# A change to a kernel

A Trainium2 kernel in raw Bass. Each change is traced through the code before it is run; then its result is given, and at the end why.

## The inputs

The reference program's inputs, by name, type and shape:

~~~text
x: float32 [4, 512, 128]
ctx_1024: float32 [4, 77, 128]
mask_1x1xSxS2_bk1: bool [1, 1, 512, 77]
g_xattn: float32 [2]
g_ffn: float32 [2]
L0_xattn_W_b: float32 [1, 128, 128]
L0_ffn_clip_x: float32 [1]
L0_ffn_clip_down: float32 [1]
L0_ffn_w_gate: float32 [352, 128]
L0_ffn_w_up: float32 [352, 128]
L0_ffn_w_down: float32 [128, 352]
L1_xattn_W_q: float32 [128, 128]
L1_xattn_W_k: float32 [128, 128]
L1_xattn_W_v: float32 [128, 128]
L1_xattn_W_o: float32 [128, 128]
L1_ffn_wqkv: float32 [24, 128]
L1_ffn_w1: float32 [8, 704, 128]
L1_ffn_w2: float32 [8, 128, 352]
~~~

## The kernel

This version passes the check below. Parts that the changes do not touch are left out, as marked.

~~~python
from contextlib import ExitStack
import numpy as np
import concourse.bass as bass
from concourse import mybir
F32, BF16, I8, I32, U32, U8 = (mybir.dt.float32, mybir.dt.bfloat16, mybir.dt.int8, mybir.dt.int32,
                               mybir.dt.uint32, mybir.dt.uint8)
ALU = mybir.AluOpType
ACT = mybir.ActivationFunctionType
AX = mybir.AxisListType
P = 128
EPS = 1e-5
QMAX = 127.0
# ... lines 13 to 15 left out
RSQRT_SEED = float(0x5F3759DF)
def flamingo_kernel(nc, x, ctx_rows, ctxT, mask, scal, wbT, w_gate, w_up, w_down,
                    wqT, wkT, wvT, woT, wqkvT, w1T, w2T, out):
    NB, S, D = x.shape
    KS = ctx_rows.shape[1]
    TB = S // P
    NT = NB * TB
    F = w_gate.shape[0]
    FC = [(c * P, min(P, F - c * P)) for c in range((F + P - 1) // P)]
    NF = len(FC)
    E = w1T.shape[0]
    H, DH = 16, 8
    HG = 32 // DH
    GC = HG * KS
    NG = H // HG
    HK = H * KS
    THIRD = (GC + 2) // 3
    HCH = [(g * GC + t * THIRD, min(THIRD, GC - t * THIRD)) for t in range(3) for g in range(NG)]
    HEADS = [(c0 // KS, (c0 + n - 1) // KS) for c0, n in HCH]
    NCH = len(HCH)
    HU = H // 2 * KS
    TOK = NB * S
    TILES_E = TOK // P
    NULL = E * TILES_E
# ... lines 40 to 45 stand in the diff
    KROWS = KM + KS
    HS = S // 2
    TR = NCH // NG
    NOWHERE = 2 * TOK
    tbl = nc.dram_tensor("expert_rows", ((NULL + 1) * P, ROW), F32, kind="Internal").ap()
    planes = nc.dram_tensor("expert_out", (2 * TOK, D), F32, kind="Internal").ap()
    ctx = ExitStack()
    with ctx:
        def sb(name, shape, dt=F32):
            return ctx.enter_context(nc.sbuf_tensor(name, shape, dt))
        def sem(name):
            return ctx.enter_context(nc.semaphore(name))
        duo = ctx.enter_context(nc.psum_tensor("duo", [P, 2, 512], F32))
# ... lines 59 to 67 stand in the diff
        ident = sb("ident", [P, P]); identb = sb("identb", [P, P], BF16)
        before = sb("before", [P, P], BF16); onesb = sb("onesb", [P, P], BF16); onesf = sb("onesf", [P, P])
        headof = sb("headof", [P, H]); tiny = sb("tiny", [P, 1]); headsel = sb("headsel", [P, HG])
        iota8 = sb("iota8", [P, TB, E])
        region = sb("region", [P, TB, E])
        tokid = sb("tokid", [P, 2, NT], I32)
# ... lines 74 to 80 stand in the diff
        winv = sb("winv", [P, 2 * NF + 1]); wq8 = sb("wq8", [P, 2 * NF, D], I8); wqb = sb("wqb", [P, 2 * NF, D], BF16)
        wguT = sb("wguT", [P, 2 * NF, P], BF16)
        wd = sb("wd", [P, F]); wd8 = sb("wd8", [P, F], I8); wdb = sb("wdb", [P, F], BF16)
        wdT = sb("wdT", [P, NF, P], BF16)
        wdrow = sb("wdrow", [P, P]); wdmul = sb("wdmul", [P, P])
        amx = sb("amx", [P, NB]); am1 = sb("am1", [P, 2]); amr = sb("amr", [1, 2])
        qs = sb("qs", [P, 2]); qi = sb("qi", [P, 2]); gus = sb("gus", [P, 2 * NF]); sdn = sb("sdn", [P, 1])
        h2T = sb("h2T", [P, NB, S]); h8 = sb("h8", [P, NB, S], I8); hb = sb("hb", [P, NB, S], BF16)
        sil = sb("sil", [P, 2, S]); amh = sb("amh", [P, NB, NF])
        NH = NB * NF * S
        space = sb("space", [P, max(NH + NH // 2 + NH // 4, 2 * NCH * S)])
        def part(at, words, pattern, dt=F32, **dims):
            v = space[:, at:at + words]
            return (v if dt == F32 else v.bitcast(dt)).rearrange(f"p ({pattern}) -> p {pattern}", **dims)
        hid = part(0, NH, "b c s", b=NB, c=NF)
        hidb = part(NH, NH // 2, "b c s", BF16, b=NB, c=NF)
        hid8 = part(NH + NH // 2, NH // 4, "b c s", I8, b=NB, c=NF)
# ... lines 98 to 111 stand in the diff
        LAP = NF * P - F
        F0 = [0, P, F - P]
        w1r = sb("w1r", [P, RING, 2 * F])
        w2_s = sb("w2_s", [P, E * NF * D])
        pay = sb("pay", [P, 2, 2, TB, ROW])
        mix = sb("mix", [P, TB, 3 * E]); qk = sb("qk", [P, TB, E, E]); qkm = sb("qkm", [P, TB, E])
        qks = sb("qks", [P, TB, E]); qkr = sb("qkr", [P, TB, E]); qkn = sb("qkn", [P, TB, E]); lg = sb("lg", [P, TB, E])
        top = sb("top", [P, TB, 8]); topi = sb("topi", [P, TB, 8], U32); topf = sb("topf", [P, TB, 2])
        oh = sb("oh", [P, 2, TB, E]); ohs = sb("ohs", [P, TB, E], BF16); prior = sb("prior", [P, NT + 1, E])
# ... lines 121 to 128 left out
        rowi = sb("rowi", [1, NTILE], I32); expi = sb("expi", [1, NTILE], I32)
        w2at = sb("w2at", [1, NTILE], I32)
# ... lines 131 to 133 left out
            used[0] += n
            names = "abcd"[:len(shape)]
            return part(used[0] - n, n, " ".join(names), **dict(zip(names, shape)))
        mpay, my, mhT = reuse(RING, ROW), reuse(RING, D), reuse(2, P)
# ... lines 138 to 153 stand in the diff
            sem(n) for n in ("am_ready", "amT_psum", "amr_ready", "amb_psum", "qscale_ready"))
        h8_ready, hb_ready, gu_psum, sil_ready, hid_ready = (
            sem(n) for n in ("h8_ready", "hb_ready", "gu_psum", "sil_ready", "hid_ready"))
        hid8_ready, hidb_ready, dn_psum, dn_ready = sem("hid8_ready"), sem("hidb_ready"), sem("dn_psum"), sem("dn_ready")
        q_psum, q_ready = sem("q_psum"), sem("q_ready")
        sC_psum, max_ready, split_ready, comb_psum, combT_ready, mneg_copied, pick_made = (
            sem(n) for n in ("sC_psum", "max_ready", "split_ready", "comb_psum", "combT_ready", "mneg_copied", "pick_made"))
        sT_psum, pT_ready, pv_psum, e_gate = sem("sT_psum"), sem("pT_ready"), sem("pv_psum"), sem("e_gate")
        ln_ready, rE_ready, oT_ready, wo_psum, xC_ready = (
            sem(n) for n in ("ln_ready", "rE_ready", "oT_ready", "wo_psum", "xC_ready"))
        mix_psum, qkm_ready, qke_ready, gd_ready, ge_ready, ohs_ready, rank_psum, slot_ready = (
            sem(n) for n in ("mix_psum", "qkm_ready", "qke_ready", "gd_ready", "ge_ready", "ohs_ready", "rank_psum", "slot_ready"))
        pay2_ready, mix_read, rank_read = sem("pay2_ready"), sem("mix_read"), sem("rank_read")
        blank_ready, tbl_blank, rows_sent = sem("blank_ready"), sem("tbl_blank"), [sem("rows_sent0"), sem("rows_sent1")]
        cnt_psum, turns_ready = sem("cnt_psum"), sem("turns_ready")
        e_load = [sem(f"e_load{i}") for i in range(RING)]
        e_scat = [sem(f"e_scat{i}") for i in range(RING)]
        e_hT_psum, e_hT, e_w1, e_sil, e_hid, e_w2, e_y = (
            sem(n) for n in ("e_hT_psum", "e_hT", "e_w1", "e_sil", "e_hid", "e_w2", "e_y"))
        lap_zero = sem("lap_zero")
        w1_load = [sem(f"w1_load{i}") for i in range(RING)]
        y_load = [sem("y_load0"), sem("y_load1")]
        out_ready, out_sent = sem("out_ready"), sem("out_sent")
# ... lines 177 to 186 left out
        quad_no = {q: n for n, q in enumerate(quads)}
        pairs = [wide[:, 0:2, :], wide[:, 2:4, :], duo[:]]
        def pair(kind, b, k, i):
            return pairs[(2 * quad_no[kind, b, k] + i) % 3]
        def emptied(place):
            kind, b, k = quads[place // 2]
            if kind == "max":
                return max_ready, 2 * (TB * b + k) + place % 2 + 1
# ... lines 195 to 200 stand in the diff
            return xs[:, b * TB:(b + 1) * TB, :]
# ... lines 202 to 213 stand in the diff
            sp.dma_start(wd[:], w_down).then_inc(ld_wb, 16)
            for t, w in ((wqT_s, wqT), (wkT_s, wkT), (wvT_s, wvT), (woT_s, woT), (wqkv_s, wqkvT)):
                sp.dma_start(t[:], w).then_inc(ld_wc, 16)
            sp.dma_start(msk[:], mask.rearrange("(j p) k -> p j k", p=P)).then_inc(ld_wc, 16)
            sp.wait_ge(va_ready, 1)
            sp.wait_ge(vblk_zero, 1)
            for c, (c0, n) in enumerate(HCH):
                for hd in range(HEADS[c][0], HEADS[c][1] + 1):
                    a, z = max(c0, hd * KS), min(c0 + n, (hd + 1) * KS)
                    l = hd % HG
                    sp.dma_start(vblk[a - c0:z - c0, c, :, l * DH:(l + 1) * DH],
                                 va[a - hd * KS:z - hd * KS, :, hd * DH:(hd + 1) * DH]).then_inc(vblk_ready, 16)
            w2v = w2_s[:].rearrange("p (e c d) -> p e c d", e=E, c=NF)
            for c, (f0, n) in enumerate(FC):
                sp.dma_start(w2v[P - n:P, :, c, :], w2T[:, f0:f0 + n, :].rearrange("e f d -> f e d")).then_inc(ld_exp, 16)
            def numbers(of, i, n, most):
                _, vs = nc.values_load_multi_w_load_instructions(
# ... lines 231 to 233 left out
            def load_w1(e, j):
                sp.dma_start(w1r[:, j, :], w1T[bass.ds(e, 1), :, :].rearrange("e d f -> d (e f)")).then_inc(w1_load[j], 16)
            def load_x(r, j):
                sp.dma_start(mpay[:, j, :], tbl[bass.ds(r, P), :]).then_inc(e_load[j], 16)
            sp.wait_ge(turns_ready, 1)
# ... lines 239 to 241 left out
            for k in range(2):
                sp.wait_ge(rows_sent[k], 16 * NT)
# ... lines 244 to 248 left out
            def next_loads(i, j, k, e, r):
                sp.wait_ge(e_w1, i - RING + 1)
                load_w1(e, j)
                sp.wait_ge(e_scat[j], 16 * k)
# ... lines 253 to 261 left out
            for j in range(RING):
                sp.wait_ge(e_scat[j], 16 * len(range(j, NTILE, RING)))
            for b in range(NB):
                if b >= 2:
                    sp.wait_ge(out_ready, b - 1)
                for k in range(2):
                    sp.dma_start(yb[:, b % 2, :, k, :], pl_v[k, b]).then_inc(y_load[b % 2], 16)
            for b in range(NB):
                sp.wait_ge(out_ready, b + 1)
                sp.dma_start(out_v[b], xb(b)).then_inc(out_sent, 16)
            sp.wait_ge(out_sent, 16 * NB)
        @block.gpsimd
        def _(pool):
            n_chain = [0]
            def link(ins):
                n_chain[0] += 1
                ins.then_inc(pool_chain, 1)
                pool.wait_ge(pool_chain, n_chain[0])
            link(pool.memset(ident[:], 0.0))
            link(pool.affine_select(out=ident[:], in_=ident[:], compare_op=ALU.not_equal, fill=1.0, base=0,
                                    pattern=[[-1, P]], channel_multiplier=1))
            pool.tensor_copy(identb[:], ident[:]).then_inc(ident_made, 1)
            pool.wait_ge(ident_made, 1)
            pool.memset(wgu[FC[-1][1]:, NF - 1::NF, :], 1.0).then_inc(pads_made, 1)
# ... lines 286 to 288 left out
            link(pool.affine_select(out=before[:], in_=onesf[:], compare_op=ALU.is_gt, fill=0.0, base=0,
                                    pattern=[[1, P]], channel_multiplier=-1))
            for t, p_, c_, n_ in ((headof, 1, -DH, H),):
                link(pool.memset(t[:], 1.0))
                link(pool.affine_select(out=t[:], in_=t[:], compare_op=ALU.is_ge, fill=0.0, base=0,
                                        pattern=[[c_, n_]], channel_multiplier=p_))
                link(pool.affine_select(out=t[:], in_=t[:], compare_op=ALU.is_ge, fill=0.0, base=DH - 1,
                                        pattern=[[-c_, n_]], channel_multiplier=-p_))
# ... lines 297 to 302 stand in the diff
                n = ((NULL + 1) // 3 + 2) // 3
# ... lines 304 to 348 stand in the diff
                pool.wait_ge(pay2_ready, b + 1)
                for j in range(TB):
                    for k in range(2):
                        t = b * TB + j
# ... lines 353 to 357 left out
            def scatter(i, j):
                pool.wait_ge(e_y, i + 1)
                pool.indirect_dma_start(planes, bass.IndirectOffsetOnAxis(ap=mpay[:, j, D:D + 1].bitcast(I32), axis=0),
                                        my[:, j, :], None, bounds_check=last_row, oob_is_err=False).then_inc(e_scat[j], 16)
            last_row = pool.to_reg(NOWHERE - 1)
            for i in range(NTILE):
                scatter(i, i % RING)
        @block.scalar
        def _(act):
# ... lines 367 to 397 stand in the diff
                act.activation(hb[:, b, :], h8[:, b, :], ACT.Copy).then_inc(hb_ready, 1)
            for u in range(NB * NF):
                c, n = u % NF, FC[u % NF][1]
                act.wait_ge(gu_psum, u + 1)
                if u >= 2:
                    act.wait_ge(hid_ready, u - 1)
                act.activation(sil[0:n, u % 2, :], wide[0:n, 2 * (u % 2), :], ACT.Silu, scale=gus[0:n, c:c + 1]).then_inc(sil_ready, 1)
            for b in range(NB):
                act.wait_ge(hid8_ready, b + 1)
                for c, (_, n) in enumerate(FC):
                    act.activation(hidb[0:n, b, c, :], hid8[0:n, b, c, :], ACT.Copy).then_inc(hidb_ready, 1)
            def copy_q(b):
                act.wait_ge(q_psum, b + 1)
                act.activation(qT[:, b, :], bank[1][:], ACT.Copy).then_inc(q_ready, 1)
# ... lines 412 to 414 left out
            def copy_comb(b):
                act.wait_ge(comb_psum, b + 1)
                act.activation(combT[0:KROWS, b % 2, :], bank[0][:].bitcast(BF16)[0:KROWS, 0:S], ACT.Copy).then_inc(combT_ready, 1)
            def expT(b, t, pair_no):
                if pair_no == 0:
                    act.wait_ge(sT_psum, TR * b + t + 1)
# ... lines 421 to 424 left out
                for i in range(2):
                    c = NG * t + 2 * pair_no + i
                    w = HCH[c][1]
                    act.activation(pT[0:w, (NCH * b + c) % (2 * NCH), :], pair("exp", b, t, pair_no)[0:w, i, :], ACT.Exp,
                                   scale=float(DH) ** -0.5).then_inc(pT_ready, 1)
            def recip(b, half):
# ... lines 431 to 434 left out
                act.activation(lnS[:, n % 2, :], obank(b, half)[:, HS:S], ACT.Ln, bias=tiny[:]).then_inc(ln_ready, 1)
                act.wait_ge(ln_ready, n + 1)
                act.activation(rE[:, n % 2, :], lnS[:, n % 2, :], ACT.Exp, scale=-1.0).then_inc(rE_ready, 1)
            def router(b, step):
                if step == 0:
# ... lines 440 to 443 left out
                    act.activation(pay[:, b % 2, 1, :, 0:D], pay[:, b % 2, 0, :, 0:D], ACT.Copy).then_inc(pay2_ready, 1)
                if step == 1:
                    act.wait_ge(qkm_ready, b + 1)
                    act.activation(qk[:], qk[:], ACT.Exp).then_inc(qke_ready, 1)
                if step == 2:
                    act.wait_ge(gd_ready, b + 1)
                    act.activation(ge[:], gd[:], ACT.Exp).then_inc(ge_ready, 1)
# ... lines 451 to 480 left out
            def e_copy_hT(i, p, buf=True):
# ... lines 482 to 484 left out
                act.activation(mhT[:, p, :], bank[3 * p][:, 0:P], ACT.Copy).then_inc(e_hT, 1)
# ... lines 486 to 506 left out
        def _(pe):
            def transpose_h(n, src):
                pe.wait_ge(h_ready, n + 1)
                if n >= 1:
                    pe.wait_ge(hT_ready, n)
                for j in range(TB):
# ... lines 513 to 539 stand in the diff
                    ins = pe.matmul(bank[3][:, j * P:(j + 1) * P], pTA[:, b % 2, j * P:(j + 1) * P], ctxr[:, b, :])
                ins.then_inc(oA_psum, 1)
            def weights_B():
                pe.wait_ge(wq_ready, 1)
                for c in range(2 * NF):
                    pe.transpose(wide[:, 1, :].bitcast(BF16)[:, c * P:(c + 1) * P], wqb[:, c, :], identb[:])
# ... lines 546 to 576 stand in the diff
                pe.transpose(bank[1][0:1, 320:320 + P], am1[:, k:k + 1], ident[:]).then_inc(amT_psum, 1)
                pe.wait_ge(amr_ready, k + 1)
                pe.matmul(bank[1][:, 448:449], onesf[0:1, :], amr[0:1, k:k + 1]).then_inc(amb_psum, 1)
            column_max(0)
            for u in range(NB * NF):
                b, c = divmod(u, NF)
                n = FC[c][1]
                if c == 0:
                    pe.wait_ge(hb_ready, b + 1)
                if u == 0:
                    pe.wait_ge(va_ready, 1)
                    pe.wait_ge(kT_ready, 1)
# ... lines 589 to 591 left out
                pe.matmul(wide[0:n, 2 * (u % 2) + 1, :], wguT[:, NF + c, 0:n], hb[:, b, :]).then_inc(gu_psum, 1)
# ... lines 593 to 609 left out
            def query(b):
# ... lines 611 to 613 left out
                pe.matmul(bank[1][:], wqT_s[:], hT[:, b % 2, :]).then_inc(q_psum, 1)
# ... lines 615 to 766 left out
            def places(i, n):
                _, vs = nc.values_load_multi_w_load_instructions(
# ... lines 769 to 790 left out
            pe.wait_ge(ld_exp, 16 * NF)
            pe.wait_ge(lap_zero, 1)
# ... lines 793 to 815 left out
        def _(dve):
            n_chain = [0]
            def link(ins):
# ... lines 819 to 839 stand in the diff
                for k in range(3):
                    link(dve.tensor_tensor(t, y, y, ALU.mult))
# ... lines 842 to 849 stand in the diff
                    ins = dve.tensor_scalar(dst[:, j, :], xs[:, (n % NB) * TB + j, :],
                                            mv[:, n, j, 0:1], rstd[:, n, j:j + 1], ALU.subtract, ALU.mult)
                ins.then_inc(h_ready, 1)
# ... lines 853 to 867 stand in the diff
                link(dve.tensor_scalar(rA[:, b, :], rA[:, b, :], th[:, 0:1], None, ALU.mult))
            def A3(b):
                dve.wait_ge(oA_psum, b + 1)
                for j in range(TB):
                    t = b * TB + j
                    ins = dve.scalar_tensor_tensor(out=xs[:, t, :], in0=bank[3][:, j * P:(j + 1) * P], scalar=rA[:, b, j:j + 1],
                                                   in1=xs[:, t, :], op0=ALU.mult, op1=ALU.add)
                ins.then_inc(xA_ready, 1)
                dve.wait_ge(xA_ready, b + 1)
                stats(NB + b)
            def A4(b):
                normalise(NB + b, h[:, b % 2])
                link(dve.tensor_reduce(amx[:, b:b + 1], h[:, b % 2], AX.XY, ALU.max, apply_absolute_value=True))
            def weights_B():
                dve.wait_ge(ld_wb, 80)
                dve.wait_ge(pads_made, 1)
                dve.tensor_reduce(wam[:, 0:2 * NF], wgu[:], AX.X, ALU.max, apply_absolute_value=True)
# ... lines 885 to 937 stand in the diff
                dve.wait_ge(amT_psum, k + 1)
                dve.tensor_reduce(amr[0:1, k:k + 1], bank[1][0:1, 320:320 + P], AX.X, ALU.max).then_inc(amr_ready, 1)
                dve.wait_ge(amb_psum, k + 1)
                link(dve.tensor_scalar(qs[:, k:k + 1], bank[1][:, 448:449], sg[:, k:k + 1], 1.0 / QMAX, ALU.mult, ALU.mult))
                link(dve.reciprocal(qi[:, k:k + 1], qs[:, k:k + 1]))
            link(dve.tensor_scalar(sg[:], th[:, 4:6], 0.5, 0.5, ALU.mult, ALU.add))
            link(dve.memset(amh[:], 0.0))
            quant_scale(0, amx[:])
            link(dve.tensor_scalar(gus[:], wsc[:, 0:2 * NF], qs[:, 0:1], None, ALU.mult))
            for b in range(NB):
                dve.wait_ge(hT_ready, NB + b + 1)
                dve.tensor_scalar(h8[:, b, :], h2T[:, b, :], qi[:, 0:1], None, ALU.mult).then_inc(h8_ready, 1)
# ... lines 950 to 966 left out
            def max_of(b, j):
                dve.wait_ge(sC_psum, TB * b + j + 1)
                for i in range(2):
                    dve.tensor_reduce(mC[:, b % 2, j, i * 2 * HG:(i + 1) * 2 * HG].rearrange("p (g l) -> p g l", g=2),
                                      pair("max", b, j, i)[:, :, 0:GC].rearrange("p g (l k) -> p g l k", l=HG),
                                      AX.X, ALU.max).then_inc(max_ready, 1)
            for b in range(NB + 1):
                if b < NB:
                    dve.wait_ge(dn_psum, b + 1)
                    dve.tensor_tensor(dn[:, b % 2], bank[2 + b % 2][:].rearrange("p (j d) -> p j d", j=TB),
                                      wdmul[:, None, :].broadcast_to([P, TB, D]), ALU.mult).then_inc(dn_ready, 1)
# ... lines 978 to 1177 left out
~~~

## The check

Each version is built for the chip and then run in the instruction-level simulator with its race detector on. The run must end, and the outputs must be finite and agree with the reference within bounds. A version can fail by a data race, a semaphore race, a deadlock, NaN or inf, wrong values, a read of memory that it has not written, or a refusal by the build. The simulator fills memory that was never written with NaN and refuses most reads of bytes that still belong to an earlier tile.

## Change 1, to the kernel above

~~~diff
--- before.py
+++ after.py
@@ -40,6 +40,7 @@
     NTILE = (2 * TOK + E * (P - 1)) // P
     ROW = D + 4
     RING = 8
+    WARM = 6
     LOOPS = (NTILE - 4) // RING
     NPART = 3
     KM = NPART * H
@@ -59,9 +60,9 @@
         bank = [ctx.enter_context(nc.psum_tensor(f"bank{i}", [P, 512], F32)) for i in range(2)] + [duo[:, 0, :], duo[:, 1, :]]
         wide = ctx.enter_context(nc.psum_tensor("wide", [P, 4, 512], F32))
         xs = sb("xs", [P, NT, D])
-        st = sb("st", [P, 2, TB, 6])
+        st = sb("st", [P, NB, TB, 6])
         mv = sb("mv", [P, 4 * NB, TB, 2])
-        rv = sb("rv", [P, NB, TB]); rt = sb("rt", [P, NB, TB]); rvp = sb("rvp", [P, TB]); rtp = sb("rtp", [P, TB])
+        rv = sb("rv", [P, NB, TB]); rt = sb("rt", [P, NB, TB]); rvp = sb("rvp", [P, NB - 1, TB]); rtp = sb("rtp", [P, NB - 1, TB])
         rstd = sb("rstd", [P, 4 * NB, TB])
         h = sb("h", [P, 2, TB, D])
         hT = sb("hT", [P, 2, S])
@@ -74,7 +75,7 @@
         scl = sb("scl", [P, 6]); th = sb("th", [P, 6]); sg = sb("sg", [P, 2])
         wbT_s = sb("wbT_s", [P, P]); ctxT_s = sb("ctxT_s", [P, NB * KS]); ctxr = sb("ctxr", [KS, NB, D])
         mA = sb("mA", [P, NB * KS])
-        nmA = sb("nmA", [P, NB, TB]); pA = sb("pA", [P, 2, TB, KS])
+        nmA = sb("nmA", [P, NB, TB]); pA = sb("pA", [P, NB, TB, KS])
         sumA = sb("sumA", [P, NB, TB]); rA = sb("rA", [P, NB, TB])
         pTA = sb("pTA", [KS, 2, S])
         wgu = sb("wgu", [P, 2 * NF, D]); wam = sb("wam", [P, 2 * NF + 1]); wsc = sb("wsc", [P, 2 * NF + 1])
@@ -98,14 +99,14 @@
         pT = part(0, 2 * NCH * S, "c s", c=2 * NCH)
         dn = sb("dn", [P, 2, TB, D])
         wqT_s = sb("wqT_s", [P, P]); wkT_s = sb("wkT_s", [P, P]); wvT_s = sb("wvT_s", [P, P]); woT_s = sb("woT_s", [P, P])
-        kT = sb("kT", [P, NB * KS]); kblk = sb("kblk", [P, NB, GC])
+        kblk = sb("kblk", [P, NB, GC])
         va = sb("va", [KS, NB, D]); vblk = sb("vblk", [P, NCH, NB, HG * DH])
         msk = sb("msk", [P, TB, KS], U8); mneg = sb("mneg", [P, TB, KS], BF16)
         qT = h2T
         mC = sb("mC", [P, 2, TB, H]); mR = sb("mR", [P, TB, H])
         comb = sb("comb", [P, 2, TB, KROWS], BF16)
         combT = sb("combT", [P, 2, S], BF16)
-        pick = sb("pick", [P, H, KS], BF16)
+        pick = sb("pick", [P, H, KS], BF16); partof = sb("partof", [P, H])
         hones = sb("hones", [P, TR, HG * DH])
         lnS = sb("lnS", [P, 2, HS]); rE = sb("rE", [P, 2, HS]); rN = sb("rN", [P, 2, HS]); oT = sb("oT", [P, S])
         wqkv_s = sb("wqkv_s", [P, 3 * E])
@@ -138,16 +139,16 @@
         msil, mhidT = reuse(2, NF, P), reuse(2, NF, P)
         yb = reuse(2, TB, 2, D)
         ld_x = [sem(f"ld_x{b}") for b in range(NB)]
-        ld_ctx, ld_scal, ld_wb, ld_wc, ld_exp = sem("ld_ctx"), sem("ld_scal"), sem("ld_wb"), sem("ld_wc"), sem("ld_exp")
+        ld_ctx, ld_ctxr, ld_scal, ld_wb, ld_wc, ld_exp = sem("ld_ctx"), sem("ld_ctxr"), sem("ld_scal"), sem("ld_wb"), sem("ld_wc"), sem("ld_exp")
         ident_made, pads_made, consts_made = sem("ident_made"), sem("pads_made"), sem("consts_made")
         pool_chain, dve_chain, act_chain = sem("pool_chain"), sem("dve_chain"), sem("act_chain")
         stats_ready, rstd_ready, h_ready, hT_psum, hT_ready = (sem("stats_ready"), sem("rstd_ready"), sem("h_ready"),
                                                                sem("hT_psum"), sem("hT_ready"))
         gates_ready = sem("gates_ready")
         mA_psum, mA_ready = sem("mA_psum"), sem("mA_ready")
-        sA_psum, sA_sub, pA_ready, pTA_psum, pTA_ready, oA_psum, xA_ready = (
-            sem(n) for n in ("sA_psum", "sA_sub", "pA_ready", "pTA_psum", "pTA_ready", "oA_psum", "xA_ready"))
-        wq_ready, wT_psum, wT_ready, wdrow_psum = sem("wq_ready"), sem("wT_psum"), sem("wT_ready"), sem("wdrow_psum")
+        sA_psum, nmA_ready, pA_ready, pTA_psum, pTA_ready, oA_psum, xA_ready = (
+            sem(n) for n in ("sA_psum", "nmA_ready", "pA_ready", "pTA_psum", "pTA_ready", "oA_psum", "xA_ready"))
+        wq8_ready, wq_ready, wT_psum, wT_ready, wdrow_psum, hsel_ready = sem("wq8_ready"), sem("wq_ready"), sem("wT_psum"), sem("wT_ready"), sem("wdrow_psum"), sem("hsel_ready")
         kv_psum, kT_ready, va_ready, vblk_zero, vblk_ready, mneg_ready = (
             sem(n) for n in ("kv_psum", "kT_ready", "va_ready", "vblk_zero", "vblk_ready", "mneg_ready"))
         am_ready, amT_psum, amr_ready, amb_psum, qscale_ready = (
@@ -195,6 +196,9 @@
             return pT_ready, NG * (TR * b + k) + 2 * (place % 2 + 1)
         def obank(b, half):
             return bank[2] if b == NB - 1 and half else bank[1][:]
+        def sbank(b):
+            return wide[:, 3, :] if b % 2 else bank[1][:]
+        rsqrt_turns = [1] + [NB + b for b in range(NB - 1)] + list(range(2 * NB, 3 * NB + 2))
         def keys(t):
             return slice(THIRD * t, THIRD * t + HCH[NG * t][1])
         def xb(b):
@@ -202,12 +206,8 @@
         block = ctx.enter_context(nc.Block())
         @block.sync
         def _(sp):
-            sp.dma_start(wbT_s[:], wbT).then_inc(ld_ctx, 16)
-            sp.dma_start(ctxT_s[:], ctxT).then_inc(ld_ctx, 16)
             for b in range(NB):
                 sp.dma_start(xb(b), x_v[b]).then_inc(ld_x[b], 16)
-            sp.dma_start(scl[:], scal[None, :].broadcast_to([P, 6])).then_inc(ld_scal, 16)
-            sp.dma_start(ctxr[:], ctx_rows.rearrange("b k d -> k b d")).then_inc(ld_ctx, 16)
             for w, k in ((w_gate, 0), (w_up, NF)):
                 sp.dma_start(wgu[:, k:k + 2, :], w[0:2 * P, :].rearrange("(c p) d -> p c d", p=P)).then_inc(ld_wb, 16)
                 sp.dma_start(wgu[0:FC[-1][1], k + 2, :], w[2 * P:F, :]).then_inc(ld_wb, 16)
@@ -297,6 +297,38 @@
             link(pool.memset(tiny[:], TINY))
             pool.memset(onesb[:], 1.0).then_inc(consts_made, 1)
             pool.wait_ge(consts_made, 2)
+            pool.iota(iota8[:], [[0, TB], [1, E]], base=0, channel_multiplier=0, allow_small_or_imprecise_dtypes=True)
+            pool.iota(region[:], [[0, TB], [TILES_E * P, E]], base=0, channel_multiplier=0,
+                      allow_small_or_imprecise_dtypes=True)
+            pool.iota(tokid[:], [[TOK, 2], [P, NT]], base=0, channel_multiplier=1)
+            link(pool.memset(hones[:], 1.0))
+            hv = hones[:].rearrange("p t (l d) -> p t l d", l=HG)
+            link(pool.affine_select(out=hv, in_=hv, compare_op=ALU.is_ge, fill=0.0, base=0,
+                                    pattern=[[THIRD, TR], [-KS, HG], [0, DH]], channel_multiplier=1))
+            link(pool.affine_select(out=hv, in_=hv, compare_op=ALU.is_ge, fill=0.0, base=KS - 1,
+                                    pattern=[[-THIRD, TR], [KS, HG], [0, DH]], channel_multiplier=-1))
+            def rsqrt(n):
+                turn_ = rsqrt_turns.index(n) + 1
+                pool.wait_ge(stats_ready, turn_)
+                k = NB - 1 if n == 1 else 1
+                y, v, t = rstd[:, n:n + k, :], rvp[:, 0:k, :], rtp[:, 0:k, :]
+                link(pool.tensor_scalar(v, mv[:, n:n + k, :, 1], EPS, None, ALU.add))
+                link(pool.tensor_scalar(y.bitcast(I32), v.bitcast(I32), -0.5, RSQRT_SEED, ALU.mult, ALU.add))
+                for k in range(3):
+                    link(pool.tensor_tensor(t, y, y, ALU.mult))
+                    link(pool.tensor_tensor(t, t, v, ALU.mult))
+                    link(pool.tensor_scalar(t, t, -0.5, 1.5, ALU.mult, ALU.add))
+                    ins = pool.tensor_tensor(y, y, t, ALU.mult)
+                    if k < 2:
+                        link(ins)
+                ins.then_inc(rstd_ready, 1)
+                pool.wait_ge(rstd_ready, turn_)
+            for n in rsqrt_turns[0:NB]:
+                rsqrt(n)
+            link(pool.tensor_tensor(partof[:], ident[:, 0:H], ident[:, H:2 * H], ALU.add))
+            link(pool.tensor_tensor(partof[:], partof[:], ident[:, 2 * H:KM], ALU.add))
+            pool.tensor_tensor(pick[:], partof[:, :, None].broadcast_to([P, H, KS]),
+                               ident[:, None, KM:KROWS].broadcast_to([P, H, KS]), ALU.add).then_inc(pick_made, 1)
             link(pool.memset(blank[:], 0.0))
             link(pool.memset(blank[:, :, D:D + 1].bitcast(I32), NOWHERE))
             for k in range(3):
@@ -304,45 +336,13 @@
                 a, z = k * n, min((k + 1) * n, (NULL + 1) // 3)
                 pool.dma_start(tbl_v[:, a:z, :], blank[:].rearrange("p r c -> p (r c)")[:, None, :]
                                .broadcast_to([P, z - a, 3 * ROW])).then_inc(tbl_blank, 16)
-            pool.memset(vblk[:], 0.0).then_inc(vblk_zero, 1)
-            pool.memset(w2_s[0:LAP, :].rearrange("p (e c d) -> p e c d", e=E, c=NF)[:, :, NF - 1, :], 0.0).then_inc(lap_zero, 1)
-            pool.iota(iota8[:], [[0, TB], [1, E]], base=0, channel_multiplier=0, allow_small_or_imprecise_dtypes=True)
-            pool.iota(region[:], [[0, TB], [TILES_E * P, E]], base=0, channel_multiplier=0,
-                      allow_small_or_imprecise_dtypes=True)
-            pool.iota(tokid[:], [[TOK, 2], [P, NT]], base=0, channel_multiplier=1)
             pool.iota(turn[:], [[1, NTILE], [0, E]], base=0, channel_multiplier=0, allow_small_or_imprecise_dtypes=True)
             pool.memset(pay[:], 0.0)
             pool.memset(prior[:, 0, :], 0.0).then_inc(consts_made, 1)
-            def rsqrt(n):
-                pool.wait_ge(stats_ready, n - 2 * NB + 1)
-                y = rstd[:, n, :]
-                link(pool.tensor_scalar(rvp[:], mv[:, n, :, 1], EPS, None, ALU.add))
-                link(pool.tensor_scalar(y.bitcast(I32), rvp[:].bitcast(I32), -0.5, RSQRT_SEED, ALU.mult, ALU.add))
-                for k in range(3):
-                    link(pool.tensor_tensor(rtp[:], y, y, ALU.mult))
-                    link(pool.tensor_tensor(rtp[:], rtp[:], rvp[:], ALU.mult))
-                    link(pool.tensor_scalar(rtp[:], rtp[:], -0.5, 1.5, ALU.mult, ALU.add))
-                    ins = pool.tensor_tensor(y, y, rtp[:], ALU.mult)
-                    if k < 2:
-                        link(ins)
-                ins.then_inc(rstd_ready, 1)
-                pool.wait_ge(rstd_ready, n - 2 * NB + 1)
-            link(pool.memset(hones[:], 1.0))
-            hv = hones[:].rearrange("p t (l d) -> p t l d", l=HG)
-            link(pool.affine_select(out=hv, in_=hv, compare_op=ALU.is_ge, fill=0.0, base=0,
-                                    pattern=[[THIRD, TR], [-KS, HG], [0, DH]], channel_multiplier=1))
-            link(pool.affine_select(out=hv, in_=hv, compare_op=ALU.is_ge, fill=0.0, base=KS - 1,
-                                    pattern=[[-THIRD, TR], [KS, HG], [0, DH]], channel_multiplier=-1))
-            link(pool.memset(pick[:], 0.0))
-            for k in range(NPART):
-                link(pool.affine_select(out=pick[:], in_=pick[:], compare_op=ALU.not_equal, fill=1.0, base=k * H,
-                                        pattern=[[1, H], [0, KS]], channel_multiplier=-1))
-            pool.affine_select(out=pick[:], in_=pick[:], compare_op=ALU.not_equal, fill=1.0, base=KM,
-                               pattern=[[0, H], [1, KS]], channel_multiplier=-1).then_inc(pick_made, 1)
             pool.wait_ge(mneg_ready, 1)
             for k in range(2):
                 pool.tensor_copy(comb[:, k, :, KM:KROWS], mneg[:]).then_inc(mneg_copied, 1)
-            for n in range(2 * NB, 3 * NB + 2):
+            for n in rsqrt_turns[NB:]:
                 rsqrt(n)
             def send(b):
                 pool.wait_ge(slot_ready, b + 1)
@@ -367,31 +367,70 @@
             def copy_hT(n, dst):
                 act.wait_ge(hT_psum, n + 1)
                 act.activation(dst, bank[0][:], ACT.Copy).then_inc(hT_ready, 1)
+            act.dma_start(wbT_s[:], wbT).then_inc(ld_ctx, 16)
+            act.dma_start(ctxT_s[:], ctxT).then_inc(ld_ctx, 16)
+            act.dma_start(scl[:], scal[None, :].broadcast_to([P, 6])).then_inc(ld_scal, 16)
+            act.dma_start(ctxr[:], ctx_rows.rearrange("b k d -> k b d")).then_inc(ld_ctxr, 16)
+            act.wait_ge(ident_made, 1)
+            act.activation(vblk[:].rearrange("p c b d -> p c (b d)"), ident[:, None, :].broadcast_to([P, NCH, P]), ACT.Copy,
+                           scale=0.0).then_inc(vblk_zero, 1)
+            act.activation(w2_s[0:LAP, :].rearrange("p (e c d) -> p e c d", e=E, c=NF)[:, :, NF - 1, :],
+                           ident[0:LAP, None, :].broadcast_to([LAP, E, P]), ACT.Copy, scale=0.0).then_inc(lap_zero, 1)
             act.wait_ge(ld_scal, 16)
             act.activation(th[:, 0:4], scl[:, 0:4], ACT.Tanh).then_inc(act_chain, 1)
             act.activation(th[:, 4:6], scl[:, 4:6], ACT.Tanh, scale=0.5).then_inc(gates_ready, 1)
+            act.wait_ge(mA_psum, 1)
+            act.activation(mA[:], wide[:, 1, 0:NB * KS], ACT.Copy).then_inc(mA_ready, 1)
             def A0(b):
                 if b >= 2:
                     act.wait_ge(sA_psum, b - 1)
                 copy_hT(b, hT[:, b % 2, :])
             def A1(b):
-                act.wait_ge(sA_sub, b + 1)
-                act.activation(pA[:, b % 2], pA[:, b % 2], ACT.Exp).then_inc(pA_ready, 1)
+                act.wait_ge(nmA_ready, b + 1)
+                for j in range(TB):
+                    ins = act.activation(pA[:, b, j, :], sbank(b)[:, j * KS:(j + 1) * KS], ACT.Exp, bias=nmA[:, b, j:j + 1])
+                ins.then_inc(pA_ready, 1)
             def A2(b):
                 act.wait_ge(pTA_psum, b + 1)
                 if b >= 2:
                     act.wait_ge(oA_psum, b - 1)
                 act.activation(pTA[:, b % 2, :], bank[2][0:KS, :], ACT.Copy).then_inc(pTA_ready, 1)
-            for b in range(2):
-                A0(b)
-            for s in range(NB + 1):
-                if s < NB:
-                    A1(s)
-                if s + 2 < NB:
-                    A0(s + 2)
-                if 0 <= s - 1 < NB:
-                    A2(s - 1)
-            for b in range(NB):
+            def weights_B():
+                act.wait_ge(wq8_ready, 1)
+                act.activation(wqb[:], wq8[:], ACT.Copy)
+                act.activation(wdb[:], wd8[:], ACT.Copy).then_inc(wq_ready, 1)
+                act.wait_ge(wT_psum, 1)
+                act.activation(wguT[:].rearrange("p c f -> p (c f)"), wide[:, 1, :].bitcast(BF16)[:, 0:2 * NF * P], ACT.Copy)
+                for c, (_, n) in enumerate(FC):
+                    act.activation(wdT[0:n, c, :], wide[0:n, 2, :].bitcast(BF16)[:, c * P:(c + 1) * P], ACT.Copy)
+                act.wait_ge(wdrow_psum, 1)
+                act.activation(wdrow[:], wide[:, 2, 2 * P:3 * P], ACT.Copy).then_inc(wT_ready, 1)
+            def weights_C():
+                act.wait_ge(kv_psum, 1)
+                act.wait_ge(hsel_ready, 1)
+                for l in range(HG):
+                    ins = act.activation(kblk[:, :, l * KS:(l + 1) * KS], wide[:, 1, 0:NB * KS].rearrange("p (b k) -> p b k", b=NB),
+                                         ACT.Copy, scale=headsel[:, l:l + 1])
+                ins.then_inc(kT_ready, 1)
+                act.wait_ge(kv_psum, 2)
+                act.activation(va[:], wide[0:KS, 3, :].rearrange("p (b d) -> p b d", b=NB), ACT.Copy).then_inc(va_ready, 1)
+            A0(0)
+            A1(0)
+            A0(1)
+            A2(0)
+            A0(2)
+            A0(3)
+            A1(1)
+            A2(1)
+            A1(2)
+            A1(3)
+            weights_B()
+            A2(2)
+            copy_hT(NB, h2T[:, 0, :])
+            A2(3)
+            copy_hT(NB + 1, h2T[:, 1, :])
+            weights_C()
+            for b in range(2, NB):
                 copy_hT(NB + b, h2T[:, b, :])
             for b in range(NB):
                 act.wait_ge(h8_ready, b + 1)
@@ -513,27 +552,40 @@
                     ins = pe.transpose(bank[0][:, j * P:(j + 1) * P], src[:, j, :], ident[:])
                 ins.then_inc(hT_psum, 1)
             pe.wait_ge(ident_made, 1)
-            pe.wait_ge(ld_ctx, 48)
-            pe.matmul(wide[:, 0, 0:NB * KS], wbT_s[:], ctxT_s[:]).then_inc(mA_psum, 1)
+            def keep_warm(count):
+                for i in range(count):
+                    pe.matmul(wide[:, 0, 0:P], identb[:], identb[:])
+            keep_warm(24)
+            pe.wait_ge(ld_ctx, 32)
+            pe.matmul(wide[:, 1, 0:NB * KS], wbT_s[:], ctxT_s[:]).then_inc(mA_psum, 1)
+            keep_warm(24)
+            def A0(n):
+                keep_warm(WARM)
+                transpose_h(n, h[:, n % 2])
             def A1(b):
+                keep_warm(WARM)
                 pe.wait_ge(hT_ready, b + 1)
                 if b == 0:
                     pe.wait_ge(mA_ready, 1)
-                if b >= 1:
-                    pe.wait_ge(sA_sub, b)
-                for j in range(TB):
-                    ins = pe.matmul(bank[1][:, j * KS:(j + 1) * KS], hT[:, b % 2, j * P:(j + 1) * P],
+                if b >= 2:
+                    pe.wait_ge(pA_ready, b - 1)
+                for j in range(TB):
+                    ins = pe.matmul(sbank(b)[:, j * KS:(j + 1) * KS], hT[:, b % 2, j * P:(j + 1) * P],
                                     mA[:, b * KS:(b + 1) * KS])
                 ins.then_inc(sA_psum, 1)
             def A2(b):
+                keep_warm(WARM)
                 pe.wait_ge(pA_ready, b + 1)
                 if b >= 1:
                     pe.wait_ge(pTA_ready, b)
                 for j in range(TB):
-                    ins = pe.transpose(bank[2][0:KS, j * P:(j + 1) * P], pA[:, b % 2, j, :], ident[:])
+                    ins = pe.transpose(bank[2][0:KS, j * P:(j + 1) * P], pA[:, b, j, :], ident[:])
                 ins.then_inc(pTA_psum, 1)
             def A3(b):
+                keep_warm(WARM)
                 pe.wait_ge(pTA_ready, b + 1)
+                if b == 0:
+                    pe.wait_ge(ld_ctxr, 16)
                 if b >= 1:
                     pe.wait_ge(xA_ready, b)
                 for j in range(TB):
@@ -546,31 +598,37 @@
                 for c, (f0, n) in enumerate(FC):
                     ins = pe.transpose(wide[0:n, 2, :].bitcast(BF16)[:, c * P:(c + 1) * P], wdb[:, f0:f0 + n], identb[:])
                 ins.then_inc(wT_psum, 1)
-                pe.matmul(wide[:, 3, 0:P], wsc[:, 2 * NF:2 * NF + 1].broadcast_to([P, P]), ident[:]).then_inc(wdrow_psum, 1)
+                pe.matmul(wide[:, 2, 2 * P:3 * P], wsc[:, 2 * NF:2 * NF + 1].broadcast_to([P, P]), ident[:]).then_inc(wdrow_psum, 1)
             def weights_C():
                 pe.wait_ge(ld_wc, 96)
                 pe.wait_ge(wT_ready, 1)
-                pe.matmul(wide[:, 0, 0:NB * KS], wkT_s[:], ctxT_s[:]).then_inc(kv_psum, 1)
+                pe.wait_ge(pA_ready, NB)
+                pe.matmul(wide[:, 1, 0:NB * KS], wkT_s[:], ctxT_s[:]).then_inc(kv_psum, 1)
                 for b in range(NB):
-                    ins = pe.matmul(wide[0:KS, 1, b * P:(b + 1) * P], ctxT_s[:, b * KS:(b + 1) * KS], wvT_s[:])
+                    ins = pe.matmul(wide[0:KS, 3, b * P:(b + 1) * P], ctxT_s[:, b * KS:(b + 1) * KS], wvT_s[:])
                 ins.then_inc(kv_psum, 1)
-            for b in range(2):
-                transpose_h(b, h[:, b % 2])
-            for s in range(NB + 2):
-                if s < NB:
-                    A1(s)
-                if s + 2 < NB:
-                    transpose_h(s + 2, h[:, s % 2])
-                if 0 <= s - 2 < NB:
-                    A3(s - 2)
-                if 0 <= s - 1 < NB:
-                    A2(s - 1)
-                if s == NB - 1:
-                    weights_B()
-                if s == NB:
-                    weights_C()
-            for b in range(NB):
-                transpose_h(NB + b, h[:, b % 2])
+            A0(0)
+            A1(0)
+            A0(1)
+            A2(0)
+            A1(1)
+            A0(2)
+            A3(0)
+            A0(3)
+            A1(2)
+            A1(3)
+            A2(1)
+            A3(1)
+            weights_B()
+            A2(2)
+            A3(2)
+            A0(NB)
+            A2(3)
+            A3(3)
+            A0(NB + 1)
+            weights_C()
+            A0(NB + 2)
+            A0(NB + 3)
             def column_max(k):
                 pe.wait_ge(am_ready, k + 1)
                 pe.wait_ge(consts_made, 1)
@@ -819,21 +877,54 @@
                 n_chain[0] += 1
                 ins.then_inc(dve_chain, 1)
                 dve.wait_ge(dve_chain, n_chain[0])
+            def own_rsqrt(n):
+                return n == 0 or n == 2 * NB - 1 or n >= 3 * NB + 2
+            def bn_stat(n, j):
+                return dve.bn_stats(st[:, n % NB, j, :], xs[:, (n % NB) * TB + j, :])
+            def bn_sum(n, j):
+                return dve.bn_aggr(mv[:, n, j, :], st[:, n % NB, j, :])
             def stats(n):
                 for j in range(TB):
-                    ins = dve.bn_stats(st[:, n % 2, j, :], xs[:, (n % NB) * TB + j, :])
+                    ins = bn_stat(n, j)
                 link(ins)
                 for j in range(TB):
-                    ins = dve.bn_aggr(mv[:, n, j, :], st[:, n % 2, j, :])
-                if 2 * NB <= n < 3 * NB + 2:
-                    ins.then_inc(stats_ready, 1)
-                elif n >= 3 * NB:
+                    ins = bn_sum(n, j)
+                if own_rsqrt(n):
                     link(ins)
                     rsqrt(mv[:, n, :, 1], rstd[:, n, :], rv[:, 0], rt[:, 0])
-                elif n % NB == NB - 1:
-                    link(ins)
-                    n -= NB - 1
-                    rsqrt(mv[:, n:n + NB, :, 1], rstd[:, n:n + NB, :], rv[:], rt[:])
+                else:
+                    ins.then_inc(stats_ready, 1)
+            def first_stats():
+                dve.wait_ge(ld_x[0], 16)
+                for j in range(TB):
+                    ins = bn_stat(0, j)
+                link(ins)
+                for j in range(TB):
+                    ins = bn_sum(0, j)
+                link(ins)
+                at = [TB]
+                def link_over(ins):
+                    n_chain[0] += 1
+                    ins.then_inc(dve_chain, 1)
+                    n, j = divmod(at[0], TB)
+                    at[0] += 1
+                    if n < NB:
+                        if j == 0:
+                            dve.wait_ge(ld_x[n], 16)
+                        bn_stat(n, j)
+                    dve.wait_ge(dve_chain, n_chain[0])
+                y, v, t = rstd[:, 0, :], rv[:, 0], rt[:, 0]
+                link_over(dve.tensor_scalar(v, mv[:, 0, :, 1], EPS, None, ALU.add))
+                link_over(dve.tensor_scalar(y.bitcast(I32), v.bitcast(I32), -0.5, RSQRT_SEED, ALU.mult, ALU.add))
+                for k in range(3):
+                    link_over(dve.tensor_tensor(t, y, y, ALU.mult))
+                    link_over(dve.scalar_tensor_tensor(out=t, in0=t, scalar=-0.5, in1=v, op0=ALU.mult, op1=ALU.mult))
+                    link_over(dve.scalar_tensor_tensor(out=y, in0=t, scalar=1.5, in1=y, op0=ALU.add, op1=ALU.mult))
+                link(bn_stat(NB - 1, TB - 1))
+                for n in range(1, NB):
+                    for j in range(TB):
+                        ins = bn_sum(n, j)
+                ins.then_inc(stats_ready, 1)
             def rsqrt(var, y, v, t):
                 link(dve.tensor_scalar(v, var, EPS, None, ALU.add))
                 link(dve.tensor_scalar(y.bitcast(I32), v.bitcast(I32), -0.5, RSQRT_SEED, ALU.mult, ALU.add))
@@ -842,8 +933,8 @@
                     link(dve.scalar_tensor_tensor(out=t, in0=t, scalar=-0.5, in1=v, op0=ALU.mult, op1=ALU.mult))
                     link(dve.scalar_tensor_tensor(out=y, in0=t, scalar=1.5, in1=y, op0=ALU.add, op1=ALU.mult))
             def normalise(n, dst):
-                if 2 * NB <= n < 3 * NB + 2:
-                    dve.wait_ge(rstd_ready, n - 2 * NB + 1)
+                if not own_rsqrt(n):
+                    dve.wait_ge(rstd_ready, rsqrt_turns.index(1 if n < NB else n) + 1)
                 if n >= 2:
                     dve.wait_ge(hT_psum, n - 1)
                 for j in range(TB):
@@ -853,15 +944,11 @@
                 dve.wait_ge(h_ready, n + 1)
             def A1(b):
                 dve.wait_ge(sA_psum, b + 1)
-                s = bank[1][:, 0:TB * KS].rearrange("p (j k) -> p j k", k=KS)
-                link(dve.tensor_reduce(nmA[:, b, :], s, AX.X, ALU.max))
-                if b >= 2:
-                    dve.wait_ge(pTA_psum, b - 1)
-                dve.tensor_tensor(pA[:, b % 2], s, nmA[:, b, :, None].broadcast_to([P, TB, KS]),
-                                  ALU.subtract).then_inc(sA_sub, 1)
+                dve.tensor_reduce(nmA[:, b, :], sbank(b)[:, 0:TB * KS].rearrange("p (j k) -> p j k", k=KS), AX.X, ALU.max,
+                                  negate=True).then_inc(nmA_ready, 1)
             def A2(b):
                 dve.wait_ge(pA_ready, b + 1)
-                link(dve.tensor_reduce(sumA[:, b, :], pA[:, b % 2], AX.X, ALU.add))
+                link(dve.tensor_reduce(sumA[:, b, :], pA[:, b], AX.X, ALU.add))
                 link(dve.reciprocal(rA[:, b, :], sumA[:, b, :]))
                 if b == 0:
                     dve.wait_ge(gates_ready, 1)
@@ -885,53 +972,38 @@
                 link(dve.tensor_reduce(wam[:, 2 * NF:], wd[:], AX.X, ALU.max, apply_absolute_value=True))
                 link(dve.tensor_scalar(wsc[:], wam[:], 1.0 / QMAX, None, ALU.mult))
                 link(dve.reciprocal(winv[:], wsc[:]))
+            def weights_B2():
                 dve.tensor_tensor(wq8[:], wgu[:], winv[:, 0:2 * NF, None].broadcast_to([P, 2 * NF, D]), ALU.mult)
-                link(dve.tensor_scalar(wd8[:], wd[:], winv[:, 2 * NF:], None, ALU.mult))
-                dve.tensor_copy(wqb[:], wq8[:])
-                dve.tensor_copy(wdb[:], wd8[:]).then_inc(wq_ready, 1)
-            def weights_B2():
-                dve.wait_ge(wT_psum, 1)
-                dve.tensor_copy(wguT[:].rearrange("p c f -> p (c f)"), wide[:, 1, :].bitcast(BF16)[:, 0:2 * NF * P])
-                for c, (_, n) in enumerate(FC):
-                    dve.tensor_copy(wdT[0:n, c, :], wide[0:n, 2, :].bitcast(BF16)[:, c * P:(c + 1) * P])
-                dve.wait_ge(wdrow_psum, 1)
-                dve.tensor_copy(wdrow[:], wide[:, 3, 0:P]).then_inc(wT_ready, 1)
+                dve.tensor_scalar(wd8[:], wd[:], winv[:, 2 * NF:], None, ALU.mult).then_inc(wq8_ready, 1)
             def weights_C():
-                dve.wait_ge(kv_psum, 1)
                 dve.wait_ge(consts_made, 2)
-                dve.tensor_reduce(headsel[:], headof[:].rearrange("p (g l) -> p l g", g=NG), AX.X, ALU.add)
-                link(dve.tensor_copy(kT[:], wide[:, 0, 0:NB * KS]))
-                for l in range(HG):
-                    ins = dve.tensor_scalar(kblk[:, :, l * KS:(l + 1) * KS], kT[:].rearrange("p (b k) -> p b k", b=NB),
-                                            headsel[:, l:l + 1], None, ALU.mult)
-                ins.then_inc(kT_ready, 1)
-                dve.wait_ge(kv_psum, 2)
-                dve.tensor_copy(va[:], wide[0:KS, 1, :].rearrange("p (b d) -> p b d", b=NB)).then_inc(va_ready, 1)
+                dve.tensor_reduce(headsel[:], headof[:].rearrange("p (g l) -> p l g", g=NG), AX.X, ALU.add).then_inc(hsel_ready, 1)
+                dve.wait_ge(ld_wc, 96)
                 dve.tensor_scalar(mneg[:], msk[:], -BIG, None, ALU.mult).then_inc(mneg_ready, 1)
-            for b in range(NB):
-                dve.wait_ge(ld_x[b], 16)
-                stats(b)
-            dve.wait_ge(mA_psum, 1)
-            dve.tensor_copy(mA[:], wide[:, 0, 0:NB * KS]).then_inc(mA_ready, 1)
-            for b in range(2):
-                normalise(b, h[:, b % 2])
-            for s in range(NB + 2):
-                if s < NB:
-                    A1(s)
-                if s + 2 < NB:
-                    normalise(s + 2, h[:, s % 2])
-                if 0 <= s - 2 < NB:
-                    A3(s - 2)
-                if 0 <= s - 1 < NB:
-                    A2(s - 1)
-                if s == NB - 2:
-                    weights_B()
-                if s == NB - 1:
-                    weights_B2()
-                if s == NB:
-                    weights_C()
-            for b in range(NB):
-                A4(b)
+            first_stats()
+            normalise(0, h[:, 0])
+            weights_B()
+            A1(0)
+            normalise(1, h[:, 1])
+            normalise(2, h[:, 0])
+            A2(0)
+            normalise(3, h[:, 1])
+            A1(1)
+            A3(0)
+            A1(2)
+            A1(3)
+            weights_B2()
+            A2(1)
+            A3(1)
+            A2(2)
+            A4(0)
+            A3(2)
+            A2(3)
+            A4(1)
+            A3(3)
+            weights_C()
+            A4(2)
+            A4(3)
             def quant_scale(k, src):
                 link(dve.tensor_reduce(am1[:, k:k + 1], src, AX.XY if k else AX.X, ALU.max))
                 dve.sem_inc(am_ready, 1)
~~~

### Trace

1. Hunks in order.
- WARM is added.
- st grows to NB slots, rvp/rtp to NB-1, pA to NB. kT is dropped and partof added.
- New semaphores are ld_ctxr, nmA_ready, wq8_ready and hsel_ready.
- sbank and rsqrt_turns are added.
- Four loads move from SP to ACT.
- Pool takes early rsqrt turns and builds pick by adds. The zeroing of vblk and the w2_s lap goes to ACT.
- ACT gains the mA copy, the exp with bias, weights_B and weights_C.
- PE gains keep_warm into `wide[:, 0]`, moves mA/k to `wide[:, 1]`, v to `wide[:, 3]` and wdrow to `wide[:, 2]`, and is unrolled.
- DVE gains first_stats and an unrolled order.

2. Loads. ld_ctx now has two DMAs and PE waits 32, the full count. `ctxr` has ld_ctxr, waited at 16 in A3(0). ld_wc has five weights plus msk, 96. ld_wb is 2+2+1 DMAs, 80. No partial count is waited on.

3. first_stats, with NB=4 (A0 runs to NB+3) and TB=4. `at` starts at 4. There are 2 + 9 = 11 link_over calls, which issue bn_stat numbers 4 to 14. `link(bn_stat(NB - 1, TB - 1))` issues the fifteenth, completing 0..15. The ld_x waits fall at 4, 8 and 12. Each arithmetic link waits for its own chain value, so y, v and t are ordered. All of st is written before bn_sum of 1..3.

4. Pool turns. rsqrt_turns is [1,4,5,6,8..13]. stats_ready goes to 1 after bn_sum of 1..3, then 2, 3, 4 from stats(4), (5), (6). stats(7) is own_rsqrt and increments nothing, and 8 gives 5. For n=1, `k = NB - 1` covers rstd 1..3. The later `for k` reuses the name only after the views exist. normalise(4) waits rstd_ready 2 and normalise(6) waits 4. These agree.

5. Could the unrolled orders deadlock?
- Opening: DVE norm0 gives h_ready 1; PE A0(0), ACT hT_ready 1, PE A1(0) sA_psum 1, DVE A1(0) nmA_ready 1, ACT A1(0) pA_ready 1.
- DVE norm1 and norm2 need rstd_ready 1 and hT_psum 1. PE A0(1) and A2(0) follow; ACT A0(1) and A2(0) answer in that order.
- Middle: PE A1(1) gives sA_psum 2 and A0(2) gives hT_psum 3. ACT A0(2) needs sA_psum 1. DVE norm3 needs hT_psum 2 and A1(1) needs sA_psum 2. PE A3(0) then A0(3). ACT A0(3), A1(1) give pA_ready 2, and PE A1(2), A1(3) need pA_ready 1 and 2. ACT A2(1) needs PE A2(1), which needs pA_ready 2.
- weights_B: DVE wq8_ready, ACT wq_ready, PE wT_psum and wdrow_psum, ACT wT_ready.
- End: A2(2), A3(2), then DVE A4(0) makes h_ready 5 for A0(4). ACT copy 4 follows, then A2(3), DVE A4(1), PE A0(5) and weights_C. DVE weights_C needs nothing from ACT's weights_C. A4(3) needs hT_psum 6, which A0(5) gives.

No cycle appears. Pool's wait on mneg_ready now sits after turns 1, 4, 5 and 6, all of which precede DVE weights_C.

6. Score banks. sbank alternates `bank[1]` and `wide[:, 3]`. PE A1(2) waits pA_ready 1, and ACT's exp was itself behind nmA_ready 1, so both readers of bank 1 are done. A1(3) waits pA_ready 2. The v matmuls into `wide[:, 3]` wait `pA_ready, NB`. pA has a slot per b, so no reuse remains. hT slot 0 is rewritten behind sA_psum 1. These hold.

7. Values of the new softmax. `negate=True` on the max gives the bias for `exp(s + bias)`. The bias is a [P,1] fp32 operand. The Trainium skill does not say how negate is applied; the result-negating reading gives s - max.

8. pick and zeros. partof sums ident columns 0..15, 16..31 and 32..47, so row p serves head p mod 16. The ident slice from KM adds the key rows, which equals the removed selects. The vblk view is [P,NCH,128] against ident's 128 columns, and 0 or 1 times 0.0 is 0. ident is complete at ident_made. Lap rows 0..LAP-1 are disjoint from the DMA's P-n..P-1.

9. wdrow is now written by ACT, while DVE makes wdmul in lines left out. DVE's printed wait `hT_ready, NB + b + 1` stands behind ACT's weights_B, so a read after it is ordered. kblk waits hsel_ready and kv_psum. keep_warm's outputs in `wide[:, 0]` have no reader, and identb is ready at ident_made.

10. Bank of wdrow. PE does
`ins = pe.transpose(wide[0:n, 2, :].bitcast(BF16)[:, c * P:(c + 1) * P], ...)`, `ins.then_inc(wT_psum, 1)`, and then at once `pe.matmul(wide[:, 2, 2 * P:3 * P], ...)`. ACT waits `wT_psum, 1`, copies `wide[:, 1]`, then reads `wide[0:n, 2, :]` three times, and only afterwards waits wdrow_psum.
Do bytes overlap? The transposes occupy 3*128*2 = 768 bytes and wdrow bytes 1024 to 1535. They are disjoint, and values survive because first_mm clears bits, not data.
Is the bank ordered? The matmul does not wait for any ACT read, and ACT's reads of wide bank 2 do not wait for wdrow_psum. The earlier text put wdrow in `wide[:, 3]`, a bank of its own. The Trainium skill's PSUM page says a TensorE write and a ScalarE read of one bank and quadrant collide even at disjoint columns, and that guarding must be by bank. ACT's first copy, 768 elements, may give the matmul time to finish, but time is not an order.

11. Other same-bank pairs. The k product in `wide[:, 1]` and v in `wide[:, 3]` are in separate banks, so ACT's kblk reads miss the v writes. `wide[:, 1]` is rewritten only behind wT_ready. bank[2] is behind pTA_ready and bank[3] behind xA_ready. Space grows about 1.5 KiB: pA, st, rvp, rtp and partof up, kT gone. The total cannot be formed.

12. Weighing. Counts, slots and values hold. The one fault is the wdrow matmul in `wide[:, 2]` beside ACT's unordered wdT copies, an unordered PSUM bank conflict. The doubt is whether the detector judges by bank or by bytes; by bytes the version would pass. The forecast is a data race.

Verdict before the run: it fails with a data race (chance of passing: 43 in 100).

### Result

The version failed with a data race.

~~~text
PsumBankConflict: PSUM bank conflict (core 0): Activation READ(wide) and the earlier PE WRITE(wide) both use PSUM bank 6, partitions 0-31, and nothing orders them: the earlier instruction is PE instruction #179 and engine Activation is only synchronized with PE instructions through #178.
Prior Instruction I-1662 :  PE Matmult out=[dt.float32@wide_set+1280:[[2048, 128], [1, 128]]] in=[dt.float32@ident_set:[[128, 128], [1, 128]], dt.float32@wsc_set+6:[[7, 128], [0, 128]]] start_tensor_calc=True stop_tensor_calc=True tile_size=(128, 128) tile_position=(0, 0)  update:S[wdrow_psum]++1
Current Instruction I-1096 : ACT Activation out=[dt.bfloat16@wdT_set:[[384, 128], [1, 128]]] in=[dt.bfloat16@wide_set+2048:[[4096, 128], [1, 128]], 0, 1, 0] func=ActivationFunctionType.Copy 
~~~

## Trying a fix

Step 10 found this fault: PE #179 is the wdrow matmul, the ACT read is the first wdT copy, and both use PSUM bank 6, which is `wide[:, 2]`. `wT_psum` covers only through #178. The repair must place the wait on `wdrow_psum` before the three wdT copies.

~~~diff
--- before.py
+++ after.py
@@ -402,7 +402,7 @@
                 act.wait_ge(wT_psum, 1)
                 act.activation(wguT[:].rearrange("p c f -> p (c f)"), wide[:, 1, :].bitcast(BF16)[:, 0:2 * NF * P], ACT.Copy)
+                act.wait_ge(wdrow_psum, 1)
                 for c, (_, n) in enumerate(FC):
                     act.activation(wdT[0:n, c, :], wide[0:n, 2, :].bitcast(BF16)[:, c * P:(c + 1) * P], ACT.Copy)
-                act.wait_ge(wdrow_psum, 1)
                 act.activation(wdrow[:], wide[:, 2, 2 * P:3 * P], ACT.Copy).then_inc(wT_ready, 1)
             def weights_C():
~~~

Every ACT read of `wide[:, 2]` now stands behind `wdrow_psum`, so behind the last PE write there. That matmul waits for nothing from ACT after `wq_ready`, so no cycle arises, and counts and space stay the same. The next PE use of the bank comes after `wT_ready`. The remaining risk is a second fault hidden by this one, likely in left-out lines such as the reader of `wdrow`; passing is more likely than not. Chance of passing: 82 in 100.

The patched version passed the check.

The run, in the simulator and not on a chip, confirms that waiting for `wdrow_psum` before the `wdT` copies orders these accesses of the two engines to the bank. That cures the fault and gives up only the overlap of those copies with the matmul. "the last PE write there" holds inside `weights_B` alone: later gate matmuls, in left-out lines, write `wide[:, 2]` again, and ACT's `Silu` reads it behind `gu_psum`. The try's "must" is too strong, because another place is PE: issue the `wdrow` matmul before the transpose that increments `wT_psum`.

## Why change 1 failed

The deciding rule is the Trainium skill's PSUM page: a TensorE write and a ScalarE read of one bank and quadrant collide even at disjoint columns, with an error and mostly wrong data read. Before the change the matmul wrote `wide[:, 3, 0:P]`, a bank apart from the two that DVE was copying. On a chip the fault bites whenever the two accesses overlap; whether ACT's first copy would usually prevent that was not run.

The trace in hindsight. The forecast was right, and step 10 decided it. The message settles the doubt of step 12, "whether the detector judges by bank or by bytes": by bank and partitions, not by bytes.

Step 11 is false in "`wide[:, 1]` is rewritten only behind wT_ready": the `wqb` transposes rewrite it after the `mA` product, behind `wq_ready` and, through A1(0), `mA_ready`. That access is still ordered.

Step 7 took the meaning of `negate=True` as a guess; the patched version passes with that line unchanged. Step 9 rests on left-out lines for the reader of `wdrow`; the pass of the patched version agrees with it.

To carry over. When a matmul's output moves into a PSUM bank that another engine still reads or writes in the same 32-partition quadrant, check that every such access is ordered against that matmul itself, even where the columns are disjoint; the wait on an earlier write to the bank does not cover it.
